# Decoder layer with self-attention, cross-attention and feed-forward in split float32r products

A Trainium2 kernel in raw Bass, and a series of changes to it. Each change is traced through the code, then its result is given.

The kernel runs four batches through self-attention, then cross-attention, then a feed-forward block, each after a normalization. `batches` walks 8 × 4 = 32 attention units, and the tensor, scalar and vector engines build their slots by sorting timed pieces, so the constants fix their issue order while semaphores order the engines against each other. Most operands are split into a high float32r part by the scalar engine and a low remainder by the vector or GpSimd engine, and the tensor engine adds three products of these parts. In the attention layers, projections and transposes share the two `G_BANK` banks through `g_full` and `g_done`; scores, values and sums have their own banks. A unit's output goes through `oT`, counted by `o_done`, `oH_done` and `oL_done`, and finished rows of `x_res` are counted by `y_done` and stored by the sync engine.

## The inputs

The reference program's inputs, by name, type and shape:

~~~text
x: float32 [4, 512, 512]
ctx_512: float32 [4, 1601, 128]
L0_attn_wq: float32 [512, 512]
L0_attn_bq: float32 [512]
L0_attn_wk: float32 [512, 512]
L0_attn_bk: float32 [512]
L0_attn_wv: float32 [512, 512]
L0_attn_bv: float32 [512]
L0_attn_wo: float32 [512, 512]
L0_attn_bo: float32 [512]
L0_xattn_Wq: float32 [512, 512]
L0_xattn_Wkv_expand: float32 [1024, 128]
L0_xattn_Wout: float32 [512, 512]
L0_ffn_proj1: float32 [2048, 512]
L0_ffn_proj1_bias: float32 [2048]
L0_ffn_proj2: float32 [512, 2048]
L0_ffn_proj2_bias: float32 [512]
L0_ffn_gate_w: float32 [512, 8]
~~~

## The kernel

This version passes the check below. Parts that the changes do not touch are left out, as marked.

~~~python
from contextlib import ExitStack
import concourse.bass as bass
from concourse import mybir
F32 = mybir.dt.float32
F32R = mybir.dt.float32r
BF16 = mybir.dt.bfloat16
ALU = mybir.AluOpType
ACT = mybir.ActivationFunctionType
AX = mybir.AxisListType
P = 128
BATCH = 4
SEQ = 512
DIM = 512
HEAD = 32
LATENT = 128
HIDDEN = 2048
KT = DIM // P
GROUPS = 4
HPG = 4
SELF, CROSS, FFN = 0, 1, 2
WQ, WK, WV, WO = range(4)
WKV2, WO2, WQ2 = 0, 1, 2
CTX_SLICE = 2
CHUNKS = HIDDEN // P
CHUNK = 2 * DIM
CHUNK_ORDER = [6, 7, 4, 5, 0, 1, 2, 3] + list(range(8, CHUNKS))
STACK = 3 * HEAD
SCALE = float(HEAD) ** -0.5
EPS = 1e-5
MASKED = -1e30
SCORES_AT = (0.0, 0.045)
MAX_AT = (0.08, 0.043)
VALUES_AFTER, SUMS_AFTER = 0.08, 0.12
K_AT = ((0.0, 0.16), (0.0, 0.2), (0.05, 0.4), (0.0, 0.2))
V_HERE_AT = ((0.16, 0.25), (0.25, 0.34))
V_NEXT_AT = ((0.25, 0.5), (0.5, 0.76))
OUT_AT = (0.36, 0.80)
STATS_AT = (0.1, 0.25, 0.4, 0.55)
AGGREGATE_AT = 0.65
NORMED_AT = (0.9, 0.95)
NORM_AT = (0.3, 0.42, 0.56, 0.70)
TURN_MAX_AT = 0.82
DIVIDE_AT = 0.83
Q_AT = (0.84, 1.0)
RAW_AT = (0.25, 0.09)
OUTPUT_AT = 0.1
LAG = 0.04
EARLY = 6
SMALL = 5
DMA = 16
LAST = 2 * BATCH - 1
STACKED = 4 * DMA
STORED = 2 * DMA
MAXED = 2 * DMA
def decoder_layer(nc, x, ctxT, wT, bq, bk, bv, bo, wq2T, wkv2T, wo2T, p1T, b1, p2T, b2, out, scratch):
    x_t = x.rearrange("b (t p) n -> b p t n", p=P)
    out_t = out.rearrange("b (t p) n -> b p t n", p=P)
    ctx = ExitStack()
    with ctx:
        def sem(name):
            return ctx.enter_context(nc.semaphore(name))
        def sb(name, shape, dt, scope=ctx):
            return scope.enter_context(nc.sbuf_tensor(name, shape, dt))
        x_res = sb("x_res", [P, BATCH * KT, DIM], F32)
        xn = sb("xn", [P, 2, DIM], F32)
        xTH = sb("xTH", [P, KT, SEQ], F32R)
# ... lines 67 to 80 left out
        b1c = sb("b1c", [P, CHUNKS], F32)
        bqc = sb("bqc", [P, GROUPS], F32)
        bkc = sb("bkc", [P, GROUPS], F32)
        m_cols = sb("m_cols", [P, HPG * KT], F32)
        attn = ExitStack()
        WH = sb("WH", [P, 4, KT, DIM], F32R, attn)
        stackQ = sb("stackQ", [P, 2, HPG, SEQ], F32R, attn)
        stackK = sb("stackK", [P, 2, HPG, SEQ], F32R, attn)
        WL = sb("WL", [P, 4, KT, DIM], F32R, attn)
        PT = sb("PT", [P, 8, SEQ], F32, attn)
        oTH = sb("oTH", [P, GROUPS, SEQ], F32R, attn)
        oTL = sb("oTL", [P, GROUPS, SEQ], F32R, attn)
        stage = sb("stage", [P, 2, SEQ], F32R, attn)
        m_row = sb("m_row", [HPG * KT, 2, P], F32R, attn)
        V = sb("V", [P, KT, DIM], F32, attn)
# ... lines 96 to 100 left out
        FH = sb("FH", [P, CHUNKS, CHUNK], F32R, ffn)
        FL = sb("FL", [P, CHUNKS, CHUNK], F32R, ffn)
# ... lines 103 to 109 left out
        PS = ctx.enter_context(nc.psum_tensor("PS", [P, 8, 512], F32))
        S_BANK, T_BANK, O_BANK, R_BANK, G_BANK = 0, 2, 4, 5, 6
        ACC_BANK, H_BANK = 0, 4
# ... lines 113 to 170 left out
        def bank(k, b):
            return G_BANK + (use(b, k) if isinstance(b, int) else 8 + k) % 2
        def use_xT(b, t):
            return b - 1, 10 + t
        def use_Q(b, g):
            return [(b - 1, 15), (b - 1, 18), (b - 1, 23), (b, 8)][g]
        def use_K(b, g):
            return [(b - 1, 16), (b - 1, 19), (b, 0), (b, 9)][g]
        def use_m(b, g):
            return [(b - 1, 22), (b, 7), (b, 14), (b, 17)][g]
        def use_V(b, t):
            return [(b - 1, 20), (b - 1, 21), (b, 1), (b, 2)][t]
        def use_Wo(b, t):
            return b + 1, 3 + t
        def units(b, g):
            return b * GROUPS + g
        def high_count(b, k):
            return b * 12 + (9 + {0: 1, 8: 2, 9: 3, 10: 4, 11: 5, 12: 6, 13: 7, 15: 8, 16: 9, 18: 10, 19: 11, 23: 12}[k])
        def G(n):
            return PS[:, bank(n[1], n[0]), :]
        def F(t):
            return PS[:, G_BANK + t % 2, :]
        def residual(row):
            return x_res[:, bass.ds(row, 1), :].rearrange("p o n -> p (o n)")
        def H(b, i):
            return PS[:, (ACC_BANK if isinstance(b, int) and b == 0 and i < 2 else H_BANK) + i % 2, :]
        def fraw(i):
            return (raw, raw2)[i % 2][:, :]
        def preceding(b, g):
            return (b, g - 1) if g else (b - 1, GROUPS - 1)
        def following(b, g, d):
            return (b, g + d) if g + d < GROUPS else (b + 1, g + d - GROUPS)
        def batches(eng, slot):
            def batch(b, layer, after):
                for g in range(GROUPS):
                    slot(b, g, layer, after)
            batch(0, SELF, SELF)
            with eng.Fori(1, BATCH - 1) as b:
                batch(b, SELF, SELF)
            batch(BATCH - 1, SELF, CROSS)
            batch(BATCH, CROSS, CROSS)
            with eng.Fori(BATCH + 1, LAST) as b:
                batch(b, CROSS, CROSS)
            batch(LAST, CROSS, FFN)
        def layers_ahead(g, layer, after):
            return [layer if g + d < GROUPS else after if after != FFN else None for d in (1, 2, 3)]
        def has_before(b):
            return not (isinstance(b, int) and b == 0)
        def spread(kind, window, n, tile=0):
            first, last = window
            return [(first + (last - first) * i / n, kind, tile, i) for i in range(n)]
        def pe_order(b, g, layer, after):
            layer1, layer2, layer3 = layers_ahead(g, layer, after)
            work = []
            for j in range(HPG * KT):
                at = SCORES_AT[0] + j * SCORES_AT[1]
                work.append((at, "scores", j // HPG, j % HPG))
                if j % HPG == HPG - 1:
                    work += [(at + VALUES_AFTER, "values", j // HPG, 0), (at + SUMS_AFTER, "sums", j // HPG, 0)]
                if layer1 is not None:
                    work.append((MAX_AT[0] + j * MAX_AT[1], "max", j // KT, j % KT))
            if layer1 is not None:
                work.append((TURN_MAX_AT, "turn_max", 0, 0))
            if layer2 is not None:
                work += spread("K", K_AT[g], KT if layer2 == SELF else 1)
            if layer3 is not None:
                work += spread("Q", Q_AT, KT)
            if g == 0:
                for t in range(2):
                    work += spread("V", V_HERE_AT[t], KT if layer == SELF else 1, 2 + t)
                if has_before(b):
                    for t in range(KT):
                        step = (OUT_AT[1] - OUT_AT[0]) / KT
                        work += spread("out", (OUT_AT[0] + t * step, OUT_AT[0] + (t + 1) * step), GROUPS, t)
            if g == 1:
                work += [(NORM_AT[t], "norm", t, 0) for t in range(KT)]
            if g == GROUPS - 1 and after != FFN:
                for t in range(2):
                    work += spread("V'", V_NEXT_AT[t], KT if after == SELF else 1, t)
            return sorted(work, key=lambda piece: piece[0])
        def queries(layer, k):
            return k * P if layer == CROSS else 0
        def keys(layer, q):
            return (q + 1) * P if layer == CROSS else SEQ
        def half(n):
            return raw[:, n % 2 * DIM:n % 2 * DIM + DIM]
        RAW = []
        for k in range(KT):
            RAW.append(((BATCH - 1, 1), [(half(k), wq2T[k * P:(k + 1) * P, :])],
                        WH[:, WQ2, k, :], WL[:, WQ2, k, :], use(*use_V(BATCH - 1, 3)) + 1))
        for k in range(2):
            RAW.append(((BATCH - 1, 1), [(half(k), wkv2T[:, k * DIM:(k + 1) * DIM])],
                        WH[:, WKV2, k, :], WL[:, WKV2, k, :], use(*use_Q(BATCH - 1, 3)) + 1))
        RAW.append(((BATCH - 1, 1), [(half(0), ctxT[0, :, 0:SEQ])],
                    WH[:, 0, CTX_SLICE, :], WL[:, 0, CTX_SLICE, :], use(*use_Q(BATCH - 1, 3)) + 1))
        FIRST_CTX = len(RAW)
        for k in range(KT):
            RAW.append(((BATCH - 1, 2), [(half(k + 1), wo2T[k * P:(k + 1) * P, :])],
                        WH[:, WO2, k, :], WL[:, WO2, k, :], use(*use_K(BATCH - 1, 3)) + 1))
        CTX_FROM = len(RAW)
        CTX_OFFSET = CTX_FROM - BATCH
        def raws_of(b, g, layer, after):
            found = [(n if n < CTX_FROM else n + BATCH - 1, src, high, low, free)
                     for n, (at, src, high, low, free) in enumerate(RAW)
                     if isinstance(b, int) and at == (b, g)]
            if g == 1 and layer == CROSS and after == CROSS:
                src = ctxT[bass.ds(b + (1 - BATCH), 1), :, 0:SEQ].rearrange("o p n -> (o p) n")
                found = [(b + CTX_OFFSET, [(half(0), src)], WH[:, 0, CTX_SLICE, :], WL[:, 0, CTX_SLICE, :],
                          use(*use_K(b, GROUPS - 1)) + 1)]
            return found
        def chunk_loads(i, buf):
            j = CHUNK_ORDER[i]
            return [(buf[:, 0:DIM].rearrange("p (k n) -> p k n", k=KT),
                     p1T.rearrange("(k p) n -> p k n", p=P)[:, :, j * P:(j + 1) * P]),
                    (buf[:, DIM:CHUNK], p2T[j * P:(j + 1) * P, :])]
        for i in range(EARLY):
            free = use(*(use_Wo(BATCH - 1, 3), use_Q(LAST, 3), use_K(LAST, 3))[i // 2])
            RAW.append(((LAST, i // 2), chunk_loads(i, raw),
                        FH[:, CHUNK_ORDER[i], :], FL[:, CHUNK_ORDER[i], :], free + 1))
        RAW_TOTAL = len(RAW) + BATCH - 1
# ... lines 291 to 299 left out
        def _(sp):
            sp.dma_start(x_res[:, 0:KT, :], x_t[0]).then_inc(x_loaded, DMA)
            for m, buf in ((WQ, PT[:, 0:4, :]), (WK, PT[:, 4:8, :]), (WV, V[:, :, :])):
                sp.dma_start(buf, wT[m].rearrange("(k p) n -> p k n", p=P)).then_inc(w_loaded[m], DMA)
            sp.wait_ge(w_ready, KT)
            sp.dma_start(PT[:, 0:4, :], wT[WO].rearrange("(k p) n -> p k n", p=P)).then_inc(w_loaded[WO], DMA)
            sp.dma_start(x_res[:, KT:BATCH * KT, :].rearrange("p (b t) n -> p b t n", b=BATCH - 1),
                         x.rearrange("b (t p) n -> p b t n", p=P)[:, 1:BATCH]).then_inc(x_rest_loaded, DMA)
            def store_parts(b, g, is_k):
                sp.wait_ge(g_done, use(*(use_K if is_k else use_Q)(b, g)) + 1)
                for part in range(2):
                    sp.dma_start(scratch[int(is_k), g % 2, part].rearrange("r h n -> h r n"),
                                 stage[:, part, :].bitcast(F32)).then_inc(stored[int(is_k)], DMA)
            def load_stacks(b, g):
                par = g % 2
                if not (isinstance(b, int) and b == 0 and g < 2):
                    sp.wait_ge(t_full, b * 64 + 16 * (g - 1))
                for is_k, stack in ((0, stackQ), (1, stackK)):
                    if is_k:
                        sp.wait_ge(stored[1], b * (GROUPS * STORED) + (g + 1) * STORED)
                    pair, single = (HEAD, 0) if is_k else (0, 2 * HEAD)
                    sp.dma_start(stack[pair:pair + 2 * HEAD, par, :, :].bitcast(F32),
                                 scratch[is_k, par].rearrange("s r h n -> (s r) h n")).then_inc(stack_in[par], DMA)
                    sp.dma_start(stack[single:single + HEAD, par, :, :].bitcast(F32),
                                 scratch[is_k, par, 0]).then_inc(stack_in[par], DMA)
            def store_max(b, g):
                par = g % 2
                sp.wait_ge(g_done, use(*use_m(b, g)) + 1)
                for j in range(2):
                    sp.dma_start(stackQ[STACK + j:STACK + j + 1, par, :, :].bitcast(F32).rearrange("o h n -> o (h n)"),
                                 m_row[:, j, :].bitcast(F32)).then_inc(m_in[par], DMA)
            for g in range(2):
                store_parts(0, g, False)
# ... lines 333 to 336 left out
            def slot(b, g, layer, after):
                layer1, layer2, layer3 = layers_ahead(g, layer, after)
                if layer2 is not None:
                    store_parts(*following(b, g, 2), True)
                    load_stacks(*following(b, g, 2))
                if layer1 is not None:
                    store_max(*following(b, g, 1))
                if layer3 is not None:
                    store_parts(*following(b, g, 3), False)
            batches(sp, slot)
            sp.wait_ge(g_full, use(*use_Wo(LAST, KT - 1)) + 1)
            sp.dma_start(b2_b[:, :], b2).then_inc(b2_loaded, DMA)
            for i in range(EARLY, CHUNKS):
                if i == EARLY + 1:
                    sp.wait_ge(raw_split, RAW_TOTAL)
                elif i > EARLY + 1:
                    sp.wait_ge(fw_ready, i - 1 - EARLY)
                for dst, src in chunk_loads(i, fraw(i)):
                    sp.dma_start(dst, src).then_inc(fw_loaded[i % 2], DMA)
            with sp.Fori(0, BATCH) as b:
                sp.wait_ge(y_done, b * KT + KT)
                sp.dma_start(out_t[bass.ds(b, 1)].rearrange("o p t n -> (o p) t n"),
                             x_res[:, bass.ds(b * KT, KT), :]).then_inc(out_stored, DMA)
            sp.wait_ge(out_stored, DMA * BATCH)
        @block.gpsimd
        def _(pool):
            pool.memset(ident[:, :], 0.0).then_inc(consts, 1)
            pool.memset(identb[:, :], 0.0).then_inc(consts, 1)
            pool.memset(mask_qk[:, :], 0.0).then_inc(consts, 1)
            pool.memset(mask_kq[:, :], 0.0).then_inc(consts, 1)
            pool.memset(mhalf[:, :], -0.5).then_inc(consts, 1)
            pool.memset(epsc[:, :], EPS).then_inc(consts, 1)
            pool.memset(ones[:, :], 1.0).then_inc(consts, 1)
            pool.wait_ge(consts, 7)
            pool.memset(stackK[STACK:STACK + 2, :, :, :].bitcast(F32), 1.0).then_inc(consts, 1)
            pool.wait_ge(consts, 8)
            for t in (ident, identb):
                pool.affine_select(out=t[:, :], in_=t[:, :], compare_op=ALU.not_equal, fill=1.0,
                                   base=0, pattern=[[-1, P]], channel_multiplier=1).then_inc(consts, 1)
            pool.affine_select(out=mask_qk[:, :], in_=mask_qk[:, :], compare_op=ALU.is_ge, fill=MASKED,
                               base=0, pattern=[[-1, P]], channel_multiplier=1).then_inc(consts, 1)
            pool.affine_select(out=mask_kq[:, :], in_=mask_kq[:, :], compare_op=ALU.is_ge, fill=MASKED,
                               base=0, pattern=[[1, P]], channel_multiplier=-1).then_inc(consts, 1)
            def root(b):
                pool.wait_ge(mv_done, b * KT + KT)
                pool.tensor_tensor(veps[:, :], mv[:, :, 1], epsc[:, :], ALU.add).then_inc(veps_done, 1)
                pool.wait_ge(veps_done, b + 1)
                pool.tensor_tensor(rstd[:, :], veps[:, :], mhalf[:, :], ALU.pow).then_inc(rstd_done, 1)
            def add_bo(b):
                for t in range(KT):
                    pool.wait_ge(xn_done, b * KT + (t + 1))
                    tile = residual(b * KT + t)
                    pool.tensor_tensor(tile, tile, bo_b[:, :], ALU.add).then_inc(bo_added, 1)
            def pass_raws(raws):
                ahead = 2 if len(raws) > 1 and len(raws[0][1]) == 1 else 1
                def load(n, src, *_):
                    if not (isinstance(n, int) and n < ahead):
                        pool.wait_ge(raw_split, n - (ahead - 1))
                    for dst, part in src:
                        pool.dma_start(dst, part).then_inc(raw_loaded[n % 2 if ahead == 2 else 0], DMA)
                for r in raws[:ahead]:
                    load(*r)
                for i, (n, src, high, low, _) in enumerate(raws):
                    pool.wait_ge(raw_high, n + 1)
                    pool.tensor_tensor(low, src[0][0] if len(src) == 1 else raw[:, :], high.bitcast(F32),
                                       ALU.subtract).then_inc(raw_split, 1)
                    if i + ahead < len(raws):
                        load(*raws[i + ahead])
            def low_output(b, g):
                pool.wait_ge(oH_done, units(b, g) + 1)
                pool.tensor_tensor(oTL[:, g, :], oT[:, :], oTH[:, g, :].bitcast(F32),
                                   ALU.subtract).then_inc(oL_done, 1)
            root(0)
            pool.wait_ge(small_loaded, DMA * SMALL)
            add_bo(0)
            def slot(b, g, layer, after):
                if not (isinstance(b, int) and b == 0 and g == 0):
                    low_output(*preceding(b, g))
                if g == 2 and after == SELF:
                    add_bo(b + 1)
                raws = raws_of(b, g, layer, after)
                if raws:
                    pass_raws(raws)
                if g == 0:
                    root(b + 1)
            batches(pool, slot)
            low_output(2 * BATCH - 1, GROUPS - 1)
            def ffn_norm(b):
                root(b + 2 * BATCH)
                for t in range(KT):
                    pool.wait_ge(xn_done, b * KT + (2 * BATCH * KT + t + 1))
                    tile = residual(b * KT + t)
                    pool.tensor_tensor(tile, tile, b2_b[:, :], ALU.add).then_inc(b2_added, 1)
            pool.wait_ge(b2_loaded, DMA)
            for t in range(KT):
                pool.wait_ge(xn_done, 2 * BATCH * KT + t + 1)
                pool.tensor_tensor(x_res[:, t, :], x_res[:, t, :], b2_b[:, :], ALU.add).then_inc(b2_added, 1)
            with pool.Fori(1, BATCH) as b:
                ffn_norm(b)
        @block.scalar
        def _(act):
            for dst, src in ((bqc[:, :], bq), (bkc[:, :], bk), (bv_b[:, :], bv), (bo_b[:, :], bo), (b1c[:, :], b1)):
                act.dma_start(dst, src).then_inc(small_loaded, DMA)
            def high_weight(m, buf):
                act.wait_ge(w_loaded[m], DMA)
                for k in range(KT):
                    nc.scalar.activation(WH[:, m, k, :], buf[:, k, :], ACT.Copy).then_inc(wH_ready, 1)
            def high_xT(b, t):
                n = use_xT(b, t)
                act.wait_ge(g_full, use(*n) + 1)
                nc.scalar.activation(xTH[:, :, t * P:(t + 1) * P],
                                     G(n).rearrange("p (k n) -> p k n", k=KT), ACT.Copy).then_inc(g_high, 1)
            def high_QK(b, g, is_k, layer):
                n = (use_K if is_k else use_Q)(b, g)
                act.wait_ge(g_full, use(*n) + 1)
                if is_k:
                    act.wait_ge(stored[0], b * (GROUPS * STORED) + (g + 1) * STORED)
                elif not (isinstance(b, int) and b == 0 and g == 0):
                    act.wait_ge(stored[1], b * (GROUPS * STORED) + g * STORED)
                if layer == SELF:
                    nc.scalar.activation(stH, G(n), ACT.Identity,
# ... lines 458 to 460 left out
            def high_output(b, g):
                act.wait_ge(o_done, units(b, g) + 1)
                if g == 0:
                    act.wait_ge(g_full, b * 24 + (8 + 7))
                nc.scalar.activation(oTH[:, g, :], oT[:, :], ACT.Copy).then_inc(oH_done, 1)
            def high_raw(n, src, high, _, free):
                act.wait_ge(g_full, free)
                act.wait_ge(*raw_arrival(n))
                nc.scalar.activation(high, src[0][0] if len(src) == 1 else raw[:, :], ACT.Copy).then_inc(raw_high, 1)
            high_weight(WQ, PT[:, 0:4, :])
            for t in range(KT):
                high_xT(0, t)
            high_weight(WK, PT[:, 4:8, :])
            act.wait_ge(small_loaded, DMA * SMALL)
            high_QK(0, 0, False, SELF)
            high_QK(0, 0, True, SELF)
# ... lines 477 to 482 left out
            def slot(b, g, layer, after):
                layer1, layer2, layer3 = layers_ahead(g, layer, after)
                work = [piece for piece in pe_order(b, g, layer, after) if piece[1] in ("scores", "norm")]
                if layer2 is not None:
                    work.append((K_AT[g][1], "K", 0, 0))
                if layer3 is not None:
                    work.append((Q_AT[1], "Q", 0, 0))
                if not (isinstance(b, int) and b == 0 and g == 0):
                    work.append((OUTPUT_AT, "output", 0, 0))
                raws = raws_of(b, g, layer, after)
                work += [(RAW_AT[0] + i * RAW_AT[1], "raw", i, 0) for i in range(len(raws))]
                for _, kind, i, h in sorted(work, key=lambda piece: piece[0]):
                    if kind == "scores":
                        k = i
                        if h == 0 and not (isinstance(b, int) and b == 0 and g == 0 and k < 2):
                            act.wait_ge(p_used, b * 16 + (4 * g + k - 1))
                        act.wait_ge(t_full, b * 64 + (16 * g + 4 * k + h + 1))
                        q0 = queries(layer, k)
                        nc.scalar.activation(PT[:, (4 * k + h) % 8, q0:SEQ], PS[:, T_BANK + h % 2, q0:SEQ],
                                             ACT.Exp, scale=SCALE).then_inc(p_ready, 1)
                    elif kind == "K":
                        high_QK(*following(b, g, 2), True, layer2)
                    elif kind == "Q":
                        high_QK(*following(b, g, 3), False, layer3)
                    elif kind == "output":
                        high_output(*preceding(b, g))
                    elif kind == "norm":
                        high_xT(b + 1, i)
                    elif kind == "raw":
                        high_raw(*raws[i])
            batches(act, slot)
            high_output(2 * BATCH - 1, GROUPS - 1)
            def high_fT(b, t):
                act.wait_ge(f_full, b * KT + (t - (KT - 1)))
                nc.scalar.activation(xTH[:, :, t * P:(t + 1) * P],
                                     F(t).rearrange("p (k n) -> p k n", k=KT), ACT.Copy).then_inc(f_high, 1)
# ... lines 519 to 525 left out
            def high_chunk(i):
                act.wait_ge(fw_loaded[i % 2], DMA * 2 * ((i - EARLY) // 2 + 1))
                nc.scalar.activation(FH[:, CHUNK_ORDER[i], :], fraw(i), ACT.Copy).then_inc(fwH_ready, 1)
            for i in range(CHUNKS):
                if i == 1:
                    act.wait_ge(g_full, use(*use_Wo(LAST, KT - 1)) + 1)
                if i and i + EARLY - 1 < CHUNKS:
                    high_chunk(i + EARLY - 1)
# ... lines 534 to 544 left out
        def _(pe):
            def product(dst, wH, wL, mH, mL, first, last):
                nc.tensor.matmul(dst, wH, mH, start=first, stop=False)
                nc.tensor.matmul(dst, wH, mL, start=False, stop=False)
                return nc.tensor.matmul(dst, wL, mH, start=False, stop=last)
            def take_bank(n):
                if not (isinstance(n[0], int) and use(*n) < 2):
                    pe.wait_ge(g_done, use(*n) - 1)
# ... lines 553 to 559 left out
            def project_QK(b, g, is_k, layer, pieces=range(KT)):
# ... lines 561 to 564 left out
                for k in pieces:
                    if k == 0:
# ... lines 567 to 569 left out
                        if g == 0 and small:
                            pe.wait_ge(raw_split, FIRST_CTX if isinstance(b, int) and b == BATCH else b + CTX_OFFSET)
                    if small:
                        mm = product(G(n), WH[:, WKV2, 0, cols], WL[:, WKV2, 0, cols],
# ... lines 574 to 579 left out
            def project_V(b, t, layer, pieces=range(KT)):
                n = use_V(b, t)
                rows = slice(t * P, (t + 1) * P)
                for k in pieces:
# ... lines 584 to 591 left out
                    if layer == CROSS or k == KT - 1:
                        mm.then_inc(g_full, 1)
            def project_out(b, t, layer, pieces=range(GROUPS)):
                n = use_Wo(b, t)
                rows = slice(t * P, (t + 1) * P)
                m = WO if layer == SELF else WO2
                for g in pieces:
                    if g == 0:
                        take_bank(n)
                        if t == 0:
                            pe.wait_ge(oL_done, units(b, GROUPS))
                    mm = product(G(n), oTH[:, g, rows], oTL[:, g, rows], WH[:, m, g, :], WL[:, m, g, :],
                                 g == 0, g == GROUPS - 1)
# ... lines 605 to 632 left out
            def transpose_max(b, g):
                n = use_m(b, g)
                take_bank(n)
                pe.wait_ge(s_done, b * 64 + 16 * (g + 1))
                nc.tensor.transpose(G(n)[0:HPG * KT, 0:P], m_cols[:, :], ident[:, :]).then_inc(g_full, 1)
            def four_heads(dst, k, layer, lhs):
                q0 = queries(layer, k)
                for h in range(HPG):
# ... lines 641 to 650 left out
            def sum_rows(b, g, k, layer):
                four_heads(R_BANK, k, layer, lambda h: ones[:, :]).then_inc(p_used, 1)
# ... lines 653 to 669 left out
            def slot(b, g, layer, after):
                layer1, layer2, layer3 = layers_ahead(g, layer, after)
                if isinstance(b, int) and b == 0 and g == 1:
                    pe.wait_ge(w_ready, 4 * KT)
                for _, kind, i, j in pe_order(b, g, layer, after):
                    if kind == "scores":
                        scores(b, g, i, j, layer)
                    elif kind == "values":
                        weigh_values(b, g, i, layer)
                    elif kind == "sums":
                        sum_rows(b, g, i, layer)
                    elif kind == "max":
                        scores_for_max(*following(b, g, 1), i, j, layer1)
                    elif kind == "turn_max":
                        transpose_max(*following(b, g, 1))
                    elif kind == "K":
                        project_QK(*following(b, g, 2), True, layer2, (j,))
                    elif kind == "Q":
                        if j == 0 and layer3 != layer and g == 1:
                            pe.wait_ge(raw_split, KT)
                        project_QK(*following(b, g, 3), False, layer3, (j,))
                    elif kind == "V":
                        project_V(b, i, layer, (j,))
                    elif kind == "V'":
                        project_V(b + 1, i, after, (j,))
                    elif kind == "out":
                        project_out(b - 1, i, SELF if isinstance(b, int) and b == BATCH else layer, (j,))
                    elif kind == "norm":
                        transpose_x(b + 1, i)
            batches(pe, slot)
            def transpose_f(b, t):
                if isinstance(b, int) and b == 1 and t < 2:
                    pe.wait_ge(g_done, use(*use_Wo(LAST, KT - 1)) + 1)
                else:
                    pe.wait_ge(f_done, b * KT + (t - 1 - KT))
# ... lines 705 to 724 left out
            def down(b, i):
# ... lines 726 to 729 left out
                elif i == 0:
                    pe.wait_ge(y_done, b * KT)
                for t in range(KT):
                    rows = slice(t * P, (t + 1) * P)
# ... lines 734 to 736 left out
            def ffn_batch(b, first, last):
                for i in range(CHUNKS):
                    if first:
                        if i < EARLY:
                            pe.wait_ge(raw_split, RAW_TOTAL - EARLY + i + 1)
                        else:
                            pe.wait_ge(fw_ready, i + 1 - EARLY)
                    up(b, i)
                    if first and i == 1:
                        for t in range(KT):
                            project_out(LAST, t, CROSS)
                    if i == CHUNKS - 1 and not last:
                        transpose_f(b + 1, 0)
                        transpose_f(b + 1, 1)
                    if i:
                        down(b, i - 1)
                if not last:
                    transpose_f(b + 1, 2)
                    transpose_f(b + 1, 3)
                down(b, CHUNKS - 1)
# ... lines 757 to 761 left out
        def _(dve):
            def low_weight(m, buf, k):
                dve.wait_ge(wH_ready, m * KT + k + 1)
                nc.vector.tensor_tensor(WL[:, m, k, :], buf[:, k, :], WH[:, m, k, :].bitcast(F32),
                                        ALU.subtract).then_inc(w_ready, 1)
            def row_of(b, layer):
                return b * KT - layer * BATCH * KT
            def norm_stats(t, first_row):
                nc.vector.bn_stats(stats[:, t, :], residual(first_row + t)).then_inc(stats_done, 1)
# ... lines 771 to 775 left out
            def norm_moments(b, first_row):
                for t in range(KT):
                    norm_stats(t, first_row)
                norm_aggregate(b)
# ... lines 780 to 789 left out
            def low_QK(b, g, is_k, layer):
                n = (use_K if is_k else use_Q)(b, g)
                dve.wait_ge(g_high, high_count(*n))
                if layer == SELF:
                    nc.vector.scalar_tensor_tensor(out=stL, in0=G(n), scalar=(bkc if is_k else bqc)[:, g:g + 1],
                                                   in1=stH.bitcast(F32), op0=ALU.add,
                                                   op1=ALU.subtract).then_inc(g_done, 1)
                else:
                    nc.vector.tensor_tensor(stL, G(n), stH.bitcast(F32), ALU.subtract).then_inc(g_done, 1)
# ... lines 799 to 812 left out
            def maximum(b, g, h, q, layer):
                dve.wait_ge(s_full, b * 64 + (16 * g + 4 * h + q + 1))
                nc.vector.tensor_reduce(m_cols[:, h * KT + q:h * KT + q + 1],
                                        PS[:, S_BANK + q % 2, 0:keys(layer, q)], AX.X, ALU.max).then_inc(s_done, 1)
            def take_max(b, g):
                n = use_m(b, g)
                dve.wait_ge(g_full, use(*n) + 1)
                if not (isinstance(b, int) and b == 0 and g == 0):
                    pb, pg = preceding(b, g)
                    dve.wait_ge(m_in[pg % 2], pb * (2 * MAXED) + MAXED * (pg // 2 + 1))
                rows = G(n)[0:HPG * KT, 0:P]
                nc.vector.tensor_scalar(m_row[:, 0, :], rows, -1.0, None, ALU.mult).then_inc(m_high, 1)
                dve.wait_ge(m_high, units(b, g) + 1)
                nc.vector.scalar_tensor_tensor(out=m_row[:, 1, :], in0=rows, scalar=-1.0,
                                               in1=m_row[:, 0, :].bitcast(F32), op0=ALU.mult,
                                               op1=ALU.subtract).then_inc(g_done, 1)
            def divide(b, g):
                dve.wait_ge(p_used, b * 16 + (4 * g + 4))
                if not (isinstance(b, int) and b == 0 and g == 0):
                    dve.wait_ge(oL_done, units(b, g))
                nc.vector.reciprocal(oT[:, :], PS[:, R_BANK, :]).then_inc(r_done, 1)
                dve.wait_ge(r_done, units(b, g) + 1)
                nc.vector.tensor_tensor(oT[:, :], PS[:, O_BANK, :], oT[:, :], ALU.mult).then_inc(o_done, 1)
            dve.wait_ge(x_loaded, DMA)
            norm_moments(0, 0)
            for k in range(KT):
# ... lines 839 to 847 left out
            for k in range(KT):
                low_weight(WK, PT[:, 4:8, :], k)
            dve.wait_ge(small_loaded, DMA * SMALL)
            low_QK(0, 0, False, SELF)
            low_QK(0, 0, True, SELF)
            low_QK(0, 1, False, SELF)
            low_QK(0, 1, True, SELF)
            for k in range(KT):
                low_weight(WV, V, k)
            for h in range(HPG):
                for q in range(KT):
                    maximum(0, 0, h, q, SELF)
            take_max(0, 0)
            low_QK(0, 2, False, SELF)
            take_V(0, 0, SELF)
            take_V(0, 1, SELF)
            for k in range(KT):
                low_weight(WO, PT[:, 0:4, :], k)
            def slot(b, g, layer, after):
                layer1, layer2, layer3 = layers_ahead(g, layer, after)
                work = [piece for piece in pe_order(b, g, layer, after) if piece[1] in ("max", "turn_max")]
                work.append((DIVIDE_AT, "divide", 0, 0))
                if layer2 is not None:
                    work.append((K_AT[g][1] + LAG, "K", 0, 0))
                if layer3 is not None:
                    work.append((Q_AT[1] + LAG, "Q", 0, 0))
                if g == 0:
                    work += [(V_HERE_AT[t][1] + LAG, "V", 2 + t, 0) for t in range(2)]
                    if has_before(b):
                        step = (OUT_AT[1] - OUT_AT[0]) / KT
                        work += [(OUT_AT[0] + (t + 1) * step, "out", t, 0) for t in range(KT)]
                    work += [(STATS_AT[t], "stats", t, 0) for t in range(KT)]
                    work.append((AGGREGATE_AT, "aggregate", 0, 0))
                    work += [(NORMED_AT[t], "normed", t, 0) for t in range(2)]
                if g == 1:
                    work += [(NORM_AT[t] + LAG, "norm", t, 0) for t in range(KT)]
                    work += [(NORM_AT[t] + LAG, "normed", t + 2, 0) for t in range(2)]
                if g == GROUPS - 1 and after != FFN:
                    work += [(V_NEXT_AT[t][1] + LAG, "V'", t, 0) for t in range(2)]
                for _, kind, i, j in sorted(work, key=lambda piece: piece[0]):
                    if kind == "max":
                        maximum(*following(b, g, 1), i, j, layer1)
                    elif kind == "turn_max":
                        take_max(*following(b, g, 1))
                    elif kind == "divide":
                        divide(b, g)
                    elif kind == "K":
                        low_QK(*following(b, g, 2), True, layer2)
                    elif kind == "Q":
                        low_QK(*following(b, g, 3), False, layer3)
                    elif kind == "V":
                        take_V(b, i, layer)
                    elif kind == "V'":
                        take_V(b + 1, i, after)
                    elif kind == "out":
                        add_residual(b - 1, i, SELF if isinstance(b, int) and b == BATCH else layer)
                    elif kind == "stats":
                        if i == 0 and isinstance(b, int) and b == 0:
                            dve.wait_ge(x_rest_loaded, DMA)
                        if i == 0 and after != SELF:
                            dve.wait_ge(g_done, use(*use_Wo(b - (BATCH - 1), KT - 1)) + 1)
                        norm_stats(i, row_of(b + 1, after))
                    elif kind == "aggregate":
                        norm_aggregate(b + 1)
                    elif kind == "normed":
                        normed(b + 1, i, row_of(b + 1, after))
                    elif kind == "norm":
                        low_xT(b + 1, i)
# ... lines 916 to 921 left out
            def low_fT(b, t):
                dve.wait_ge(f_high, b * KT + (t + 1 - KT))
                nc.vector.tensor_tensor(xTL[:, :, t * P:(t + 1) * P], F(t).rearrange("p (k n) -> p k n", k=KT),
                                        xTH[:, :, t * P:(t + 1) * P].bitcast(F32), ALU.subtract).then_inc(f_done, 1)
# ... lines 926 to 929 left out
                nc.vector.tensor_copy(hidH[:, i % 2, :], hid[:, i % 2, :]).then_inc(h_high, 1)
                dve.wait_ge(h_high, b * CHUNKS + (i + 1))
                nc.vector.tensor_tensor(hidL[:, i % 2, :], hid[:, i % 2, :], hidH[:, i % 2, :].bitcast(F32),
                                        ALU.subtract).then_inc(h_ready, 1)
            def norm_first(b):
                for t in (0, 1):
                    normed(b + 2 * BATCH, t, b * KT)
            def norm_transposed(b):
                for t in range(KT):
                    low_fT(b, t)
                    if t < 2:
                        normed(b + 2 * BATCH, t + 2, b * KT)
            def take_out(b):
                dve.wait_ge(h_used, b * CHUNKS + CHUNKS)
                for t in range(KT):
                    dve.wait_ge(b2_added, b * KT + (t + 1))
                    tile = residual(b * KT + t)
                    nc.vector.tensor_tensor(tile, tile, PS[:, ACC_BANK + t, :], ALU.add).then_inc(y_done, 1)
            def ffn_batch(b, first, last):
                for i in range(CHUNKS):
                    if first and i == 1:
                        for t in range(KT):
                            add_residual(LAST, t, CROSS)
                    if first and i and i + EARLY - 1 < CHUNKS:
                        low_chunk(i + EARLY - 1)
                    if i == 8 and not last:
                        norm_moments(b + (2 * BATCH + 1), b * KT + KT)
                    if i == CHUNKS - 1 and not last:
                        norm_first(b + 1)
                    split_hidden(b, i)
                if not last:
                    norm_transposed(b + 1)
                take_out(b)
            ffn_batch(0, True, False)
            with dve.Fori(1, BATCH - 1) as b:
                ffn_batch(b, False, False)
            ffn_batch(BATCH - 1, False, True)
_WEIGHTS = ("L0_attn_wq", "L0_attn_wk", "L0_attn_wv", "L0_attn_wo")
def kernel(**inputs):
    import numpy as np
    import concourse.bacc as bacc
    from concourse.bass_utils import run_bass_kernel_spmd
    def rows(name):
        return np.ascontiguousarray(np.broadcast_to(np.asarray(inputs[name]), (P, DIM)))
    def columns(name):
        return np.ascontiguousarray(np.asarray(inputs[name]).reshape(-1, P).T)
    def turned(name):
        return np.ascontiguousarray(np.swapaxes(np.asarray(inputs[name]), -1, -2))
# ... lines 978 to 994 left out
    args = [nc.dram_tensor(n, a.shape, mybir.dt.from_np(a.dtype), kind="ExternalInput").ap() for n, a in arrays.items()]
    out = nc.dram_tensor("out", (BATCH, SEQ, DIM), F32, kind="ExternalOutput").ap()
    scratch = nc.dram_tensor("scratch", (2, 2, 2, HEAD, HPG, SEQ), F32, kind="Internal").ap()
# ... lines 998 to 1001 left out
~~~

## The check

Each version is built for the chip and then run in the instruction-level simulator with its race detector on. The run must end, and the outputs must be finite and agree with the reference within bounds. A version can fail by a data race (a PSUM bank conflict among them), a semaphore race, a deadlock, NaN or inf, wrong values, a read of memory that it has not written, or a refusal by the build. The simulator fills memory that was never written with NaN and refuses most reads of bytes that still belong to an earlier tile.

## Change 1, to the kernel above

~~~diff
--- before.py
+++ after.py
@@ -28,22 +28,22 @@
 SCALE = float(HEAD) ** -0.5
 EPS = 1e-5
 MASKED = -1e30
-SCORES_AT = (0.0, 0.045)
-MAX_AT = (0.08, 0.043)
+SCORES_AT = (0.0, 0.038)
+MAX_AT = (0.03, 0.042)
 VALUES_AFTER, SUMS_AFTER = 0.08, 0.12
 K_AT = ((0.0, 0.16), (0.0, 0.2), (0.05, 0.4), (0.0, 0.2))
 V_HERE_AT = ((0.16, 0.25), (0.25, 0.34))
-V_NEXT_AT = ((0.25, 0.5), (0.5, 0.76))
-OUT_AT = (0.36, 0.80)
+V_NEXT_AT = ((0.25, 0.45), (0.45, 0.66))
+OUT_AT = (0.36, 0.78)
 STATS_AT = (0.1, 0.25, 0.4, 0.55)
 AGGREGATE_AT = 0.65
 NORMED_AT = (0.9, 0.95)
-NORM_AT = (0.3, 0.42, 0.56, 0.70)
-TURN_MAX_AT = 0.82
-DIVIDE_AT = 0.83
+NORM_AT = (0.28, 0.40, 0.52, 0.64)
+TURN_MAX_AT = (0.80, 0.72, 0.72, 0.72)
+DIVIDE_AT = 0.81
 Q_AT = (0.84, 1.0)
-RAW_AT = (0.25, 0.09)
-OUTPUT_AT = 0.1
+RAW_AT = (0.3, 0.09)
+OUTPUT_AT = 0.2
 LAG = 0.04
 EARLY = 6
 SMALL = 5
@@ -230,7 +230,7 @@
                 if layer1 is not None:
                     work.append((MAX_AT[0] + j * MAX_AT[1], "max", j // KT, j % KT))
             if layer1 is not None:
-                work.append((TURN_MAX_AT, "turn_max", 0, 0))
+                work.append((TURN_MAX_AT[g], "turn_max", 0, 0))
             if layer2 is not None:
                 work += spread("K", K_AT[g], KT if layer2 == SELF else 1)
             if layer3 is not None:
@@ -387,21 +387,21 @@
                     pool.wait_ge(xn_done, b * KT + (t + 1))
                     tile = residual(b * KT + t)
                     pool.tensor_tensor(tile, tile, bo_b[:, :], ALU.add).then_inc(bo_added, 1)
-            def pass_raws(raws):
-                ahead = 2 if len(raws) > 1 and len(raws[0][1]) == 1 else 1
-                def load(n, src, *_):
-                    if not (isinstance(n, int) and n < ahead):
-                        pool.wait_ge(raw_split, n - (ahead - 1))
-                    for dst, part in src:
-                        pool.dma_start(dst, part).then_inc(raw_loaded[n % 2 if ahead == 2 else 0], DMA)
-                for r in raws[:ahead]:
-                    load(*r)
+            def ahead(raws):
+                return 2 if len(raws) > 1 and len(raws[0][1]) == 1 else 1
+            def load_raw(raws, i):
+                n, src = raws[i][:2]
+                if not (isinstance(n, int) and n < ahead(raws)):
+                    pool.wait_ge(raw_split, n - (ahead(raws) - 1))
+                for dst, part in src:
+                    pool.dma_start(dst, part).then_inc(raw_loaded[n % 2 if ahead(raws) == 2 else 0], DMA)
+            def low_raws(raws):
                 for i, (n, src, high, low, _) in enumerate(raws):
                     pool.wait_ge(raw_high, n + 1)
                     pool.tensor_tensor(low, src[0][0] if len(src) == 1 else raw[:, :], high.bitcast(F32),
                                        ALU.subtract).then_inc(raw_split, 1)
-                    if i + ahead < len(raws):
-                        load(*raws[i + ahead])
+                    if i + ahead(raws) < len(raws):
+                        load_raw(raws, i + ahead(raws))
             def low_output(b, g):
                 pool.wait_ge(oH_done, units(b, g) + 1)
                 pool.tensor_tensor(oTL[:, g, :], oT[:, :], oTH[:, g, :].bitcast(F32),
@@ -410,13 +410,14 @@
             pool.wait_ge(small_loaded, DMA * SMALL)
             add_bo(0)
             def slot(b, g, layer, after):
+                raws = raws_of(b, g, layer, after)
+                for i in range(ahead(raws) if raws else 0):
+                    load_raw(raws, i)
                 if not (isinstance(b, int) and b == 0 and g == 0):
                     low_output(*preceding(b, g))
                 if g == 2 and after == SELF:
                     add_bo(b + 1)
-                raws = raws_of(b, g, layer, after)
-                if raws:
-                    pass_raws(raws)
+                low_raws(raws)
                 if g == 0:
                     root(b + 1)
             batches(pool, slot)
~~~

The change retimes many schedule constants, makes `TURN_MAX_AT` a value per group, and issues each slot's first raw loads before `low_output`. Two things are to be checked: whether the re-sorted pieces still take the `G_BANK` banks in the order that the `use_*` numbers state, and whether each early load overwrites `raw` only after `raw_split` shows its previous contents were read.

Slot 0 numbers its bank uses K, V 2 and 3, four outs, m, Q. On the tensor engine the last pieces of the first three kinds stand at 0.12, 0.3175 and 0.754, m at 0.80, and Q starts at 0.84. Slot 1 has K to 0.15, norms 0.28 to 0.64, m 0.72, Q; slot 2 has K to 0.3125, m, Q; slot 3 has K to 0.15, V' 0.25 to 0.6075, m, Q. All match the numbers. The vector engine, counting `g_done`, takes outs to 0.78 before 0.80, and norms to 0.68 and V' at 0.49 and 0.70 before 0.72. The last `max`, 0.66, precedes every `turn_max`.

Slots (3, 1) and (3, 2) load raws 0 to 10 into alternating halves. Load n awaits `raw_split` at n - 1, so raw n - 2, the half's former content, was subtracted; that subtraction awaited `raw_high`, so the scalar engine had read it too. The later context loads and the chunk loads have `ahead` 1 and await n, covering every earlier raw. A slot's first loads await subtractions issued in earlier slots of the same queue, so nothing later is needed. The last sums stand at 0.57 + 0.12 = 0.69, before `divide` at 0.81, and `high_output` at 0.2 precedes the scalar engine's raws from 0.3, as `low_output` precedes `low_raws`.

Verdict: it passes the check.

Result: the version passed the check.

## Change 2, to the kernel above

~~~diff
--- before.py
+++ after.py
@@ -353,11 +353,15 @@
                     sp.wait_ge(fw_ready, i - 1 - EARLY)
                 for dst, src in chunk_loads(i, fraw(i)):
                     sp.dma_start(dst, src).then_inc(fw_loaded[i % 2], DMA)
-            with sp.Fori(0, BATCH) as b:
+            with sp.Fori(0, BATCH - 1) as b:
                 sp.wait_ge(y_done, b * KT + KT)
                 sp.dma_start(out_t[bass.ds(b, 1)].rearrange("o p t n -> (o p) t n"),
                              x_res[:, bass.ds(b * KT, KT), :]).then_inc(out_stored, DMA)
-            sp.wait_ge(out_stored, DMA * BATCH)
+            for t in range(KT):
+                row = (BATCH - 1) * KT + t
+                sp.wait_ge(y_done, row + 1)
+                sp.dma_start(out_t[BATCH - 1, :, t, :], x_res[:, row, :]).then_inc(out_stored, DMA)
+            sp.wait_ge(out_stored, DMA * (BATCH - 1 + KT))
         @block.gpsimd
         def _(pool):
             pool.memset(ident[:, :], 0.0).then_inc(consts, 1)
~~~

The change stores the last batch of `x_res` as `KT` separate row-tile DMAs, each after its own `y_done` wait, and raises the final `out_stored` count. Two things are to be checked: whether `y_done` at `row + 1` implies that the final add into tile `row` has landed, and whether `DMA * (BATCH - 1 + KT)` equals the sum of all increments of `out_stored`.

`take_out(b)` adds into tiles t = 0 to 3 in ascending order and each add carries `.then_inc(y_done, 1)`. For batch 3, tile t is `row` = 12 + t, and its add makes increment number `row + 1`, from 13 to 16. The Trainium skill's PSUM page states that the VectorE queue is strict FIFO and that an update attached to an engine instruction fires on its completion. Count `row + 1` therefore means that the add into `x_res[:, row, :]` has landed. The add for the next tile may still run during the DMA, but it writes a different row, and each DMA reads and writes only its own `[128, 512]` tile.

`sp.Fori(0, BATCH - 1)` makes three trips, awaiting `y_done` at 4, 8 and 12, and three DMAs add 3 × 16 = 48 to `out_stored`. The four tile stores add 4 × 16 = 64. The sum is 112, and `DMA * (BATCH - 1 + KT)` is 16 × 7 = 112. Only this full total is awaited, so shared use of the semaphore hides no unfinished store. Together the seven DMAs cover all sixteen rows.

Verdict: it passes the check.

Result: the version passed the check.

## Change 3, to the kernel above

This one passes the check and is taken as given; later changes start from it.

~~~diff
--- before.py
+++ after.py
@@ -40,10 +40,9 @@
 NORMED_AT = (0.9, 0.95)
 NORM_AT = (0.3, 0.42, 0.56, 0.70)
 TURN_MAX_AT = 0.82
-DIVIDE_AT = 0.83
 Q_AT = (0.84, 1.0)
 RAW_AT = (0.25, 0.09)
-OUTPUT_AT = 0.1
+OUTPUT_AT = 0.2
 LAG = 0.04
 EARLY = 6
 SMALL = 5
@@ -866,7 +865,8 @@
             def slot(b, g, layer, after):
                 layer1, layer2, layer3 = layers_ahead(g, layer, after)
                 work = [piece for piece in pe_order(b, g, layer, after) if piece[1] in ("max", "turn_max")]
-                work.append((DIVIDE_AT, "divide", 0, 0))
+                if not (isinstance(b, int) and b == 0 and g == 0):
+                    work.append((-1.0, "divide", 0, 0))
                 if layer2 is not None:
                     work.append((K_AT[g][1] + LAG, "K", 0, 0))
                 if layer3 is not None:
@@ -890,7 +890,7 @@
                     elif kind == "turn_max":
                         take_max(*following(b, g, 1))
                     elif kind == "divide":
-                        divide(b, g)
+                        divide(*preceding(b, g))
                     elif kind == "K":
                         low_QK(*following(b, g, 2), True, layer2)
                     elif kind == "Q":
@@ -945,6 +945,7 @@
                     dve.wait_ge(b2_added, b * KT + (t + 1))
                     tile = residual(b * KT + t)
                     nc.vector.tensor_tensor(tile, tile, PS[:, ACC_BANK + t, :], ALU.add).then_inc(y_done, 1)
+            divide(LAST, GROUPS - 1)
             def ffn_batch(b, first, last):
                 for i in range(CHUNKS):
                     if first and i == 1:
~~~

## Change 4, on top of change 3

~~~diff
--- before.py
+++ after.py
@@ -945,7 +945,6 @@
                     dve.wait_ge(b2_added, b * KT + (t + 1))
                     tile = residual(b * KT + t)
                     nc.vector.tensor_tensor(tile, tile, PS[:, ACC_BANK + t, :], ALU.add).then_inc(y_done, 1)
-            divide(LAST, GROUPS - 1)
             def ffn_batch(b, first, last):
                 for i in range(CHUNKS):
                     if first and i == 1:
~~~

The change removes the `divide(LAST, GROUPS - 1)` call that stands before `ffn_batch` on the vector engine. Two things are to be checked: whether `o_done` still reaches the count that `high_output(2 * BATCH - 1, GROUPS - 1)` awaits, and whether `project_out(LAST, t, CROSS)` still finds `oL_done` at `units(b, GROUPS)` with the last unit's output in `oTH` and `oTL`.

`divide` adds one to `o_done` per call. In the version it starts from, each vector slot calls `divide(*preceding(b, g))` and the very first slot calls none. `batches` makes 8 × 4 = 32 slots, so they divide units 0 to 30 and `o_done` ends at 31. The removed call was unit 31's. On the scalar queue, behind `batches(act, slot)`, `high_output(2 * BATCH - 1, GROUPS - 1)` awaits `o_done` at `units(7, 3) + 1` = 32. The scalar engine parks there, with the rest of its feed-forward work behind it.

`oH_done` would get its 32nd count from that parked activation, so `low_output(7, 3)` waits on the Pool queue and `oL_done` stays at 31. `project_out(LAST, t, CROSS)` awaits `units(7, 4)` = 32 at t = 0; columns 3 of `oTH` and `oTL` still hold unit (6, 3). Its projections never fill a bank, so the sync engine's `g_full` wait for `use_Wo(LAST, KT - 1)` cannot pass either. The vector engine has left its slots, and its `ffn_batch` calls no `divide`. The missing count never comes, and the engines deadlock.

Verdict: it deadlocks.

Result: the version deadlocked.

~~~text
DeadlockException: Deadlock detected!
simulate(): machine quiescent with 54 timeline(s) still parked — deadlock:
  core 0 I-10926: parked on SemWait { wait: SyncWait { sync_type: semaphore, id: 148, ant_name: Some("h_gelu"), wait_mode: sem_ge_imm, wait_value: Some(1), wait_reg: None }, receive_overhead_ns: 7 }
  core 0 I-10928: parked on DeviceAcquire { device: Engine { engine: DVE, component: WAIT_STAGE }, role: OTHER, parts: DeviceParts { mask: 65535, mode: 0 } }
  core 0 I-10930: parked on DeviceAcquire { device: Engine { engine: DVE, component: WAIT_STAGE }, role: OTHER, parts: DeviceParts { mask: 65535, mode: 0 } }
  core 0 I-10932: parked on DeviceAcquire { device: Engine { engine: DVE, component: WAIT_STAGE }, role: OTHER, parts: DeviceParts { mask: 65535, mode: 0 } }
[cut]
~~~
